# A change to a kernel

A Trainium2 kernel in Tile. Each change is traced through the code before it is run; then its result is given, and at the end why.

## The inputs

The reference program's inputs, by name, type and shape:

~~~text
x: float32 [4, 32, 128, 128]
L0_conv_norm1_w: float32 [1]
L0_conv_norm1_b: float32 [1]
L0_conv_Kcw: float32 [1, 32, 32, 17, 2]
L0_conv_Ksw: float32 [32, 1]
L0_conv_Qcw: float32 [1, 32, 32, 17, 2]
L0_conv_Qsw: float32 [32, 1]
L0_conv_Vcw: float32 [1, 32, 32, 17, 2]
L0_conv_Vsw: float32 [32, 1]
L0_conv_Pcw: float32 [32, 1, 64, 33, 2]
L0_conv_Psw: float32 [1, 32]
L0_conv_attn_w: float32 [1]
L0_conv_attn_b: float32 [1]
L0_conv_norm2_w: float32 [1]
L0_conv_norm2_b: float32 [1]
L0_conv_m0cw: float32 [1, 1, 64, 33, 2]
L0_conv_m0sw: float32 [1, 1]
L0_conv_m1cw: float32 [1, 1, 64, 33, 2]
L0_conv_m1sw: float32 [1, 1]
L0_conv_mon_w: float32 [1]
L0_conv_mon_b: float32 [1]
L1_attn_W1: float32 [256, 16]
L1_attn_b1: float32 [16]
L1_attn_w2: float32 [16, 1]
L1_attn_b2: float32 [1]
L1_ffn_router_w: float32 [128, 8]
L1_ffn_router_b: float32 [8]
L1_ffn_expert_w: float32 [8, 128, 128]
L1_ffn_expert_b: float32 [8, 128]
~~~

## The kernel

This version passes the check below. Parts that the changes do not touch are left out, as marked.

~~~python
import numpy as np
import concourse.bass as bass
import concourse.tile as tile
from concourse import mybir
from concourse.masks import make_identity
F32 = mybir.dt.float32
AF = mybir.ActivationFunctionType
ALU = mybir.AluOpType
AX = mybir.AxisListType
PSUM = bass.MemoryType.PSUM
P = 128
B, T, H, C = 4, 32, 128, 128
NH = 32
KX, KY = 64, 33
# ... lines 15 to 20 left out
NE = 8
IC = 1024
NB = IC // P
# ... lines 24 to 28 left out
def _constants():
# ... lines 30 to 34 left out
    rows = np.concatenate([c, -s, -c], 1)
# ... lines 36 to 47 left out
    p = np.arange(P)
    twice_p = np.where(p[:, None] % 64 == 0, 1.0, 2.0)
    half = [(p[:, None] < 64).astype(np.float64), (p[:, None] >= 64).astype(np.float64)]
    rows_of = np.concatenate([twice_p * half[0], twice_p * half[1], *half], 1)
    same = (p[:, None] % 32 == np.arange(32)[None, :]).astype(np.float64)
    block = (p[:, None] // 32 == np.arange(4)[None, :]).astype(np.float64)
    eye = np.eye(32)
    comb = np.zeros((4, 32, 3, 32))
# ... lines 56 to 60 left out
    of_group = p[:, None] // 4 == np.arange(32)[None, :]
    by_p = np.concatenate(
        [rows, inv_rows, cols1, cols2, *mcol, same, block, twice_p, rows_of, comb.reshape(P, 96), halves, group, of_group / 4],
# ... lines 64 to 67 left out
KR = 64 + KY
NCONST = 192 + 128 + 2 * NX + 3 * KR + 32 + 4 + 1 + 4 + 96 + 64 + P + 32
NM = KX * KY
NK = 13
def _signs():
    groups = []
    a = 0
    for m in GROUP_SIZES:
        s = np.zeros((A + 1, 2**m), np.float32)
# ... lines 77 to 79 left out
        groups.append(s)
        a += m
    groups[0][A] = 1.0
    return np.concatenate(groups, 1)
def _inv_std(nc, small, out, var, eps, nhalf):
    n = out.shape[1]
# ... lines 86 to 98 stand in the diff
            eng = nc.sync if g % 16 == 0 else nc.scalar
            eng.dma_start(out=xt[:, g : g + GI], in_=x[b, g : g + GI].rearrange("t w c -> w t c"))
        return xt
    loaded = load(0)
    cst = const.tile([P, NCONST], F32, name="cst")
    nc.sync.dma_start(out=cst, in_=by_p)
    icols = const.tile([KR, 2, P], F32, name="icols")
    nc.sync.dma_start(out=icols, in_=inv_cols)
    icol, icol_m = icols[: 2 * KY, 0], icols[:, 1]
    at = [0]
    def columns(n):
        at[0] += n
        return cst[:, at[0] - n : at[0]]
    rows = columns(192)
    inv = columns(128)
    cols1, cols2 = columns(NX), columns(NX)
    mcol, mcol_re, mcol_im = columns(KR), columns(KR), columns(KR)
    same, block, twice, rows_of = columns(32), columns(4), columns(1), columns(4)
    comb, halves, group, of_group = columns(96), columns(64), columns(P), columns(32)
# ... lines 118 to 124 stand in the diff
    nc.vector.memset(one_of_8, 0.0)
    nc.vector.memset(one_of_8[:, 7:8], 1.0)
    ones = const.tile([P, P], F32, name="ones")
    nc.vector.memset(ones, 1.0)
    mre, mim, cross = [], [], []
    for n in range(2):
        w = const.tile([KR, 2, KX], F32, name=f"mw{n}")
        nc.vector.memset(w, 0.0)
        m = const.tile([KR, 2, KX], F32, name=f"mm{n}", tag="mm")
# ... lines 134 to 136 left out
        for r in (0, 64):
            for k in (slice(1, 32), slice(33, 64)):
# ... lines 139 to 143 left out
        wi = const.tile([KR, 2, KX], F32, name=f"mi{n}")
        nc.vector.tensor_scalar(wi[:, 0], w[:, 1], -1.0, None, ALU.mult)
        nc.vector.tensor_copy(wi[:, 1], w[:, 1])
        mre.append(w[:, 0])
        mim.append(wi)
    cross = const.tile([KR, KX], F32, name="cross")
    nc.vector.tensor_scalar(cross, mre[1], twice[:KR], None, ALU.mult)
    w_re = const.tile([P, KA, NH], F32, name="w_re")
    w_im = const.tile([P, KA, NH], F32, name="w_im")
    qk = const.tile([NH, NH], F32, name="qk")
    gb = const.tile([P, 2, 2, NM], F32, name="gb")
    hs = const.tile([NH, 4], F32, name="hs")
    nc.scalar.dma_start(out=hs, in_=heads)
    ks, qs, vs, psw = (hs[:, i : i + 1] for i in range(4))
    pv = const.tile([2 * NH, 1], F32, name="pv")
    nc.scalar.dma_start(out=pv[:NH], in_=heads[:, 2:3])
    nc.scalar.dma_start(out=pv[NH:], in_=heads[:, 2:3])
    psw2 = const.tile([2 * NH, 1], F32, name="psw2")
    nc.scalar.dma_start(out=psw2[:NH], in_=heads[:, 3:4])
    nc.scalar.dma_start(out=psw2[NH:], in_=heads[:, 3:4])
    nc.vector.tensor_mul(pv, pv, psw2)
    work = [
        tc.tile_pool(name="l0_grp", bufs=2),
# ... lines 167 to 181 stand in the diff
        out = per_image(name)
        if isinstance(b, float) or b.shape[1] == 1:
            nc.vector.tensor_scalar(out, a, b, None, op)
# ... lines 185 to 187 left out
    def inv_std(name, var, n=T):
        ve, r, t = (one(f"{name}{k}", n) for k in ("_ve", "", "_t"))
        nc.vector.tensor_scalar(ve, var, 1e-5, None, ALU.add)
        nc.scalar.activation(r, ve, AF.Ln)
        nc.scalar.activation(r, r, AF.Exp, scale=-0.5)
# ... lines 193 to 197 left out
    def stats(name, st):
        pk = small.tile([P, 2, T], F32, name="pk", tag="pk")
        sq = small.tile([P, T, 2], F32, name="pk_sq", tag="pk_sq")
        nc.vector.tensor_tensor(pk[:, 0], st[:, :, 1], st[:, :, 4], ALU.add)
        nc.vector.tensor_tensor(pk[:, 1], st[:, :, 2], st[:, :, 5], ALU.add)
        nc.vector.tensor_mul(sq, st[:, :, 1::3], st[:, :, 1::3])
# ... lines 204 to 207 left out
        m = ps.tile([P, 2, T], F32, name="m", tag="wide")
# ... lines 209 to 214 left out
    def forward(images, c1, c2, take, change=None):
        n = c1.shape[1]
        z = grp.tile([P, GI, 192], F32, name="z", tag="z")
        for k in range(0, GI, 2):
            pz = ps.tile([P, 2, 192], F32, name="pz", tag="a")
# ... lines 220 to 224 left out
        for k in range(0, GI, 4):
            px = ps.tile([P, 4, n], F32, name="px", tag="b")
# ... lines 227 to 230 left out
    def forward_rows(images, take):
        z = grp.tile([P, GI, 2, KX], F32, name="zr", tag="z")
        for k in range(0, GI, 4):
            pz = ps.tile([P, 4, P], F32, name="pz4", tag="a")
            for j in range(4):
                nc.tensor.matmul(pz[:, j], images[k + j], rows[:, :P], start=True, stop=True)
            evacuate(z[:, k : k + 4].rearrange("p t r x -> p t (r x)"), pz)
            px = ps.tile([KR, 4, 2, KX], F32, name="px4", tag="b")
            four = slice(k, k + 4)
# ... lines 240 to 243 left out
    def inverse_rows(spec, take):
        for k in range(0, GI, 4):
            pv2 = ps.tile([P, 4, P], F32, name="pv4", tag="a")
            for j in range(4):
                nc.tensor.matmul(pv2[:, j], spec[:, k + j], icol_m, start=True, stop=True)
            v = grp.tile([P, 4, P], F32, name="vr", tag="v", bufs=3)
            evacuate(v, pv2)
            four = ps.tile([P, 4, C], F32, name="four4", tag="b")
            nc.tensor.matmul(four, inv, v, start=True, stop=True)
            take(k, four)
    def inverse(spec, take):
        for k in range(0, GI, 4):
            pv2 = ps.tile([2 * KY, 4, P], F32, name="pv2", tag="a")
            for j in range(4):
                nc.tensor.matmul(pv2[:, j], spec[:, k + j], inv, start=True, stop=True)
            v = grp.tile([2 * KY, 4, P], F32, name="v", tag="v", bufs=3)
            evacuate(v, pv2)
            four = ps.tile([P, 4, C], F32, name="four", tag="b")
# ... lines 262 to 270 stand in the diff
        nc.tensor.matmul(m, matrix, src, start=True, stop=True)
        return m
    def one(name, n=1):
        return small.tile([P, n], F32, name=name, tag=name)
    def image_sums(b, xt):
        rows8 = ps.tile([64, 4, C], F32, name="rows8", tag="wide")
        for g in GROUPS:
            xx2 = grp.tile([P, GI, C], F32, name="xx2", tag="pr", bufs=6)
            nc.scalar.activation(xx2, xt[:, g : g + GI], AF.Square)
            for h in range(2):
                m = g // 4 + h
                for k, src in enumerate((xt[:, 4 * m : 4 * m + 4], xx2[:, 4 * h : 4 * h + 4])):
# ... lines 283 to 289 left out
        ev = grp.tile([64, 4, C], F32, name="ev", tag="v", bufs=3)
        nc.scalar.copy(ev, rows8)
        s12 = ps.tile([P, 2, 512], F32, name="s12", tag="wide")[:, :, :T]
        for j in range(4):
            for k in range(2):
                r = slice(32 * k, 32 * k + 8)
                nc.tensor.matmul(s12[:, k, j::4], ev[r, j], ident[r, r], start=True, stop=True)
        sv = small.tile([P, 2, T], F32, name="sv", tag="pk_sq")
# ... lines 298 to 306 left out
        gr, _ = inv_std("gn_r", gv, 1)
        gs = one("gs")
        nc.vector.tensor_mul(gs, gm, gr)
        both = small.tile([P, 2, 32], F32, name="both", tag="both")
        nc.vector.tensor_scalar(both[:, 0], of_group, gr, None, ALU.mult)
        nc.vector.tensor_scalar(both[:, 1], of_group, gs, -1.0, ALU.mult, ALU.mult)
        by_group = small.tile([P, 2, 32], F32, name="by_group", tag="by_group")
        nc.vector.tensor_copy(by_group, sums("bg", ones, both))
        n = 1 + 2 * KY
        colg = small.tile([P, 2, n], F32, name="colg", tag="colg")
# ... lines 317 to 328 left out
        y12 = small.tile([P, 2, T], F32, name="y12", tag="pk")
# ... lines 330 to 339 left out
        nc.vector.tensor_tensor(yv, my[:, 1], yv, ALU.subtract)
        yr, _ = inv_std("n1_r", yv)
        ysc = scalars(ALU.mult, "n1_s", yr, par[:, N1W : N1W + 1])
# ... lines 343 to 349 stand in the diff
        out = []
        for ri in range(2):
            t = prep.tile([NH, KX, KA], F32, name=f"{name}_{ri}", tag=f"{tag}_{ri}")
            nc.gpsimd.memset(t, 0.0)
            nc.vector.tensor_copy(t[:, 0:16, :], raw[:, 0:16, :, ri])
            nc.vector.tensor_copy(t[:, 48:64, :], raw[:, 16:32, :, ri])
            c0 = prep.tile([NH, KX], F32, name=f"{name}_c0_{ri}", tag=f"c0_{ri}")
            nc.vector.tensor_copy(c0, t[:, :, 0])
            op = ALU.add if ri == 0 else ALU.subtract
            nc.vector.tensor_tensor(t[:, 1:, 0], c0[:, 1:], c0[:, :0:-1], op)
            nc.vector.tensor_scalar(t[:, 1:, 0], t[:, 1:, 0], 0.5, None, ALU.mult)
            if ri == 1:
                nc.vector.memset(t[:, 0:1, 0], 0.0)
            out.append(t)
# ... lines 364 to 368 left out
    t1 = prep.tile([NH, KX, KA], F32, name="t1")
    t2 = prep.tile([NH, KX, KA], F32, name="t2")
    wd = prep.tile([NH, KA, 2, KX], F32, name="wd", tag="wd")
    for part, (a, b, c, d, op) in enumerate(
# ... lines 373 to 376 left out
    ):
# ... lines 378 to 384 left out
        dst = (w_re, w_im)[part]
# ... lines 386 to 405 left out
    def spectra_of_images(b, xt, normed):
        _, colg, m128, ysc = normed
# ... lines 408 to 424 left out
        for part in range(2):
# ... lines 426 to 435 left out
    def value_weights():
# ... lines 437 to 442 left out
        for ri, (b, d, op) in enumerate(
            ((v_re, v_im, ALU.subtract), (v_im, v_re, ALU.add))
        ):
            g = prep.tile([NH, KX, KY], F32, name=f"g{ri}", tag="wd")
            nc.scalar.activation(g, pw[:, :, :, ri], AF.Copy, scale=vs)
# ... lines 448 to 451 left out
            nc.sync.dma_start(out=gd[ri], in_=g.rearrange("n x y -> n (x y)"))
            for k in range(2):
                nc.sync.dma_start(
                    out=gb[:, k, ri],
                    in_=gd[ri, 16 * k : 16 * k + 16].unsqueeze(0).to_broadcast([8, 16, NM]),
                )
    def attention_weights(b, front):
        xx, xm, _ = front
        xs = per_image("xs")
        nc.vector.tensor_copy(xs, xx[:, :, 0])
        xp = ps.tile([P, KA, T], F32, name="xp", tag="wide")
        for y0, n in ((0, 16), (16, 1)):
            nc.scalar.copy(xp[:, y0 : y0 + n], xm[:, y0 : y0 + n])
        tt = [P, T, T]
        so = ps.tile([T, T], F32, name="so", tag="wide")
        xh = per_image("xh")
        nc.vector.tensor_scalar(xh, xs, 0.5, None, ALU.mult)
        for yy in range(KA, 32):
            nc.tensor.matmul(so, xx[:, :, 1 + KY + yy], xx[:, :, 1 + KY + yy], start=yy == KA, stop=False)
        nc.tensor.matmul(so, xh, xs, start=False, stop=True)
        sod = grp.tile([T, T, T], F32, name="sod", tag="pr", bufs=6)
        nc.vector.tensor_tensor(
            sod,
            ident[:T, :T].unsqueeze(2).to_broadcast([T, T, T]),
            so.unsqueeze(1).to_broadcast([T, T, T]),
            ALU.mult,
        )
        sp = ps.tile([P, T, 16], F32, name="sp", tag="b")
        for yy in range(KA):
            xs_p = xp[:, yy].unsqueeze(2).to_broadcast(tt)
            xs_s = xm[:, yy].unsqueeze(2).to_broadcast(tt)
            pa = grp.tile(tt, F32, name="pa", tag="pr", bufs=6)
# ... lines 484 to 493 stand in the diff
                nc.tensor.matmul(
                    sp[32 * j : 32 * j + 32],
                    wt[:, yy],
                    pp[:, :, 16 * h : 16 * h + 16],
                    start=yy == 0,
                    stop=yy == KA - 1,
                )
        spt = grp.tile([P, T, 16], F32, name="spt", tag="v", bufs=3)
        nc.scalar.copy(spt, sp)
        nn = [2 * NH, T, 16]
        sc = ps.tile(nn, F32, name="sc", tag="wide")
# ... lines 505 to 519 left out
        ph = grp.tile(nn, F32, name="ph", tag="pr", bufs=6)
        mx = small.tile([2 * NH, 16], F32, name="mx", tag="mx")
        nc.vector.tensor_reduce(mx, sc.rearrange("n s t -> n t s"), AX.X, ALU.max)
        nc.vector.tensor_tensor(ph, sc, mx.unsqueeze(1).to_broadcast(nn), ALU.subtract)
        nc.scalar.activation(ph, ph, AF.Exp)
        sm = small.tile([2 * NH, 16], F32, name="sm", tag="mx")
        nc.vector.tensor_reduce(sm, ph.rearrange("n s t -> n t s"), AX.X, ALU.add)
        nc.vector.reciprocal(sm, sm)
        nc.vector.tensor_tensor(ph, ph, sm.unsqueeze(1).to_broadcast(nn), ALU.mult)
        prd = dram.tile([2, T, 16, T], F32, name=f"prd_{b}")
        pr = big.tile([P, 4, 2, T], F32, name=f"pr_{b}", tag="prob")
# ... lines 531 to 539 left out
            eng.dma_start(
                out=pr[:, :, k], in_=prd[k].rearrange("(i s) n t -> (s n) i t", i=4)
            )
# ... lines 543 to 554 stand in the diff
        if b + 1 < B:
            loaded = load(b + 1)
        ph, pr = weights
        cp = per_image("cp")
        sel = scalars(ALU.mult, "sel", same, ysc)
        for h in range(2):
            r = slice(32 * h, 32 * h + 32)
            cm = ps.tile([P, T, 16], F32, name="cm", tag="a")
            nc.tensor.matmul(cm, pv[r].to_broadcast([NH, P]), ph[r], start=True, stop=True)
            cd = grp.tile([P, T, 16], F32, name="cd", tag="v", bufs=3)
            nc.vector.tensor_tensor(cd, cm, sel.unsqueeze(2).to_broadcast([P, T, 16]), ALU.mult)
# ... lines 566 to 568 left out
        nc.vector.tensor_add(cp, cp, same)
        bd = small.tile([P, 4, T], F32, name="bd", tag="bd")
        nc.vector.tensor_tensor(
            bd,
            block.unsqueeze(2).to_broadcast([P, 4, T]),
            cp.unsqueeze(1).to_broadcast([P, 4, T]),
            ALU.mult,
        )
        q = big.tile([P, T, C], F32, name=f"q_{b}", tag="q")
        def skips(c0):
            px = ps.tile([P, 4, P], F32, name="pxt", tag="a")
            for k in range(4):
                for j in range(4):
                    nc.tensor.matmul(
                        px[32 * j : 32 * j + 32, k],
                        xt[:, :, c0 + 4 * k + j],
                        ident,
# ... lines 586 to 588 left out
            xq = grp.tile([P, 4, P], F32, name="xq", tag="v", bufs=3)
            for k in range(4):
                g = c0 // 4 + k
                nc.scalar.activation(
# ... lines 593 to 596 left out
                    scale=by_group[:, 0, g : g + 1],
                )
            sk = ps.tile([P, 16, T], F32, name="sk", tag="b")
# ... lines 600 to 603 left out
            nc.scalar.copy(q[:, :, c0 : c0 + 16], sk.rearrange("w c t -> w t c"))
        both = big.tile([P, 2, NM], F32, name=f"rs_{b}", tag="spec")
        rs = both[:, 0].rearrange("p (x y) -> p x y", y=KY)
        at_c = 0
        for x0 in range(0, KX, NK):
            nk = min(NK, KX - x0)
            m = nk * KY
            po = ps.tile([P, NK * KY], F32, name="po", tag="a")[:, :m]
            for i in range(4):
                xb = late.tile([P, 2, NK * KY], F32, name="xb", tag="xb")[:, :, :m]
                for r in range(2):
                    nc.sync.dma_start(
                        out=xb[:, r],
                        in_=xd[8 * i : 8 * i + 8, r, x0 : x0 + nk]
                        .rearrange("s x y -> s (x y)")
                        .unsqueeze(1)
                        .to_broadcast([8, 16, m]),
                    )
                xw = ps.tile([P, 2, 512], F32, name="xw", tag="wide")[:, :, :m]
                for r in range(2):
                    nc.scalar.copy(xw[:, r], xb[:, r])
                for k in range(2):
# ... lines 626 to 635 stand in the diff
                                po[32 * j : 32 * j + 32],
                                pr[:, i, k],
                                u[:, r],
# ... lines 639 to 644 left out
            nc.scalar.copy(rs[:, x0 : x0 + nk].rearrange("p x y -> p (x y)"), po)
        yf = both[:, 1].rearrange("p (t r y) -> p t r y", t=T, r=2)
        for y0 in range(0, KY, 8):
            n = min(8, KY - y0)
            py = ps.tile([P, 8, 2, T], F32, name="py", tag="b")
            for k in range(n):
                for part in range(2):
                    nc.tensor.matmul(
                        py[64 * part : 64 * part + 64, k],
                        rs[:, :, y0 + k],
                        comb[:, 32 * part : 32 * part + 64],
# ... lines 656 to 659 left out
        st = grp.tile([P, T, 6], F32, name="st", tag="st")
        for g in GROUPS:
            def add_p(k, four):
                i = slice(g + k, g + k + 4)
                nc.vector.tensor_tensor(q[:, i], q[:, i], four, ALU.add)
                for t in range(g + k, g + k + 4):
                    nc.vector.bn_stats(st[:, t], q[:, t])
            inverse(yf[:, g : g + GI].rearrange("p t r y -> p t (r y)"), add_p)
        qm, qv = stats("q", st)
        qr, _ = inv_std("q_r", qv)
# ... lines 670 to 672 left out
        r2, _ = inv_std("r2", va)
# ... lines 674 to 681 left out
        def spectra(layer, src):
            spec = big.tile([KR, T, 2, KX], F32, name="spec", tag="spec")
            sq = big.tile([KR, 2, T // 2, 2, KX], F32, name="sqs", tag="yq"[layer])
            shape = [KR, 4, 2, KX]
# ... lines 686 to 691 left out
            for g in GROUPS:
                def weighted(k, px):
                    i = slice(g + k, g + k + 4)
                    part = grp.tile(shape, F32, name="part", tag="part", bufs=2)
# ... lines 696 to 703 left out
        def weighed(name, sq, weights=None):
            s = small.tile([KR, T // 2], F32, name=f"{name}_s", tag=f"{name}_s")
            for k in range(0, T // 2, 8):
                part = sq[:, k : k + 8]
# ... lines 708 to 721 left out
            m = ps.tile([P, T], F32, name="ms", tag="wide")
            for h in range(2):
                k = h + (0 if weights is None else 2)
                by_row = rows_of[:KR, k : k + 1].to_broadcast([KR, P])
# ... lines 726 to 742 left out
        gl = big.tile([P, T, C], F32, name=f"g_{b}", tag="y")
        st = grp.tile([P, T, 6], F32, name="st", tag="st")
        for g in GROUPS:
            def gelu(k, four):
                for j in range(4):
# ... lines 748 to 751 left out
                    nc.scalar.activation(
                        gl[:, t],
                        gl[:, t],
                        AF.Gelu,
                        bias=hb[:, t : t + 1],
                        scale=hs0[:, t : t + 1],
                    )
# ... lines 759 to 771 stand in the diff
        s1 = par[:, S1 : S1 + 1]
        nc.vector.tensor_mul(vc, vc, r1)
        nc.vector.tensor_scalar(vc, vc, s1, 2.0, ALU.mult, ALU.mult)
        nc.vector.tensor_mul(v1, v1, r1)
# ... lines 776 to 779 left out
        rm, _ = inv_std("rm", v1)
        nc.vector.tensor_scalar(rm, rm, par[:, MW : MW + 1], None, ALU.mult)
        c3 = scalars(ALU.mult, "c3", rm, r1)
        c2 = scalars(ALU.mult, "c2", rm, s1)
        cq = scalars(ALU.mult, "cq", ra, qm)
        cg = scalars(ALU.mult, "cg", c2, glm)
        nc.vector.tensor_tensor(cq, cq, cg, ALU.add)
# ... lines 787 to 793 stand in the diff
                nc.scalar.activation(
                    gl[:, t],
                    gl[:, t],
                    AF.Identity,
                    bias=cq[:, t : t + 1],
                    scale=c2[:, t : t + 1],
                )
            nc.gpsimd.tensor_tensor(xr[:, i], xr[:, i], gl[:, i], ALU.add)
            def last(k, four):
                for j in range(4):
                    t = g + k + j
                    nc.vector.scalar_tensor_tensor(
                        xr[:, t], four[:, j], c3[:, t : t + 1], xr[:, t], ALU.mult, ALU.add
# ... lines 807 to 812 stand in the diff
    nc = tc.nc
    nblk = T
    pools = [
# ... lines 816 to 819 left out
        tc.tile_pool(name="l1_ps", bufs=1, space=PSUM),
    ]
    const, keys, work, small, ps = (p.__enter__() for p in pools)
    tc.keep_in_program_order(nc.scalar.preload_act_table_set("natural_log_exp_and_others"))
    ident = const.tile([P, P], F32, name="ident1")
    make_identity(nc, ident)
    par = const.tile([P, NSMALL], F32, name="par1")
    nc.sync.dma_start(out=par, in_=small_row.partition_broadcast(P))
    nhalf = const.tile([P, 1], F32, name="nhalf1")
    nc.vector.memset(nhalf, -0.5)
    wr = const.tile([P, NE], F32, name="wr")
    nc.sync.dma_start(out=wr, in_=router_w)
    we = const.tile([P, NE, C], F32, name="we")
    nc.scalar.dma_start(out=we, in_=expert_w.rearrange("e d c -> d e c"))
    later = const.tile([P, 2, P], F32, name="later")
    nc.gpsimd.memset(later, 1.0)
    nc.gpsimd.affine_select(
# ... lines 837 to 841 left out
        pattern=[[0, 2], [1, P]],
        channel_multiplier=-1,
    )
    rank = const.tile([P, NE], F32, name="rank")
    for e in range(NE):
        nc.vector.memset(rank[:, e : e + 1], float(NE - e))
    centre = const.tile([P, P + 1], F32, name="centre")
    nc.vector.tensor_scalar(centre[:, :P], ident, 1.0 / C, None, ALU.subtract)
    nc.vector.memset(centre[:, P:], 1.0 / C)
    def misc(name):
        return ps.tile([P, 512], F32, name=name, tag="m")
# ... lines 853 to 897 left out
    def norm_pieces(src, dst, nb, beside=True):
        st = small.tile([P, NB, 6], F32, name="st", tag="ln_st", bufs=3)
        mv = small.tile([P, NB, 2], F32, name="mv", tag="ln_mv", bufs=3)
        r = small.tile([P, NB], F32, name="r", tag="ln_r", bufs=3)
        mr = small.tile([P, NB], F32, name="mr", tag="ln_mr", bufs=3)
        engine = nc.gpsimd if beside else nc.vector
# ... lines 904 to 909 left out
        def scale():
# ... lines 911 to 921 left out
        after = [(NONE, 0.6, 0.0, lambda k=k: aggregate(k)) for k in range(0, nb, 4)]
# ... lines 923 to 956 left out
        sums, after = norm_pieces(xc, own_kx, NB, beside)
# ... lines 958 to 962 left out
    def finish(b, i0, nb, att):
# ... lines 964 to 966 left out
        def stat(tag):
            return small.tile([P, NB], F32, name=tag, tag=tag)[:, :nb]
# ... lines 969 to 986 left out
        hot1, hot2, wgt = (
            small.tile([P, NB, NE], F32, name=n, tag=n)[:, :nb] for n in ("hot1", "hot2", "wgt")
        )
        top1, top2, vm, w1 = (stat(n) for n in ("top1", "top2", "vm", "w1"))
        at = {}
# ... lines 992 to 998 left out
        def first():
# ... lines 1000 to 1035 left out
        sums, after = norm_pieces(xc, x2, nb)
# ... lines 1037 to 1061 left out
    live = {}
    def begin(c, beside=True):
        b, i0 = chunks[c]
        if i0 == 0:
            own = (keys.tile([P, nblk, C], F32, name=f"kx_{b}", tag="kx"),) + tuple(
                keys.tile([P, nblk * P], F32, name=f"{n}_{b}", tag=n) for n in ("ke", "kf")
            )
        else:
            own = state[c - 1][0]
        qs, norm, pieces = prepare(b, i0, own, beside)
        state[c] = (own, qs)
        return norm, pieces
    def operands(u, part):
        c, h, _, _, parts = units[u]
# ... lines 1076 to 1082 left out
    def products(u):
        todo = []
# ... lines 1085 to 1097 left out
        for o, _, _, k, q in sorted(todo, key=lambda t: (t[1] > 0, t[2])):
            nc.tensor.matmul(o, k, q, start=True, stop=True)
    def attend(u):
        c, h, _, is_last, parts = units[u]
# ... lines 1102 to 1125 left out
    norm_1, todo = begin(1, beside=False)
# ... lines 1127 to 1129 left out
    end, ended, ending, keeper = first_unit[1] - 1, [], [], []
    with tc.manual_schedule():
        for u in range(len(units) + 4):
            products(u)
            if u < len(units):
                lo = units[u][2]
# ... lines 1136 to 1139 left out
            if 0 <= u - 1 < len(units):
                v = u - 1
                lo = units[v][2]
# ... lines 1143 to 1149 left out
            if u < len(units):
                lo = units[u][2]
                r = live[u, "r"]
                nc.scalar.activation(r[:, :, lo:], r[:, :, lo:], AF.Exp, scale=-1.0)
            if 0 <= u - 2 < len(units):
                c, h, lo, _, parts = units[u - 2]
                e = live[u - 2, "e"]
                nc.scalar.activation(e[:, lo:], e[:, lo:], AF.Exp)
                if parts[0][0] >= chunks[c][1] + h * QB:
                    own = e[:, lo : lo + len(parts) * P].rearrange("p (k c) -> p k c", c=P)
                    nc.gpsimd.tensor_tensor(own, own, later[:, : len(parts)], ALU.mult)
            if 0 <= u - 4 < len(units):
                attend(u - 4)
                c, h, _, is_last, _ = units[u - 4]
# ... lines 1164 to 1168 left out
            if starts and u >= starts[0][0] and not todo:
                _, c, end = starts.pop(0)
                todo = sum(begin(c), [])
# ... lines 1172 to 1174 left out
            queues = sorted(ended, key=lambda p: len(p) <= 2 * NB)
            queues.insert(0 if hurry else 2, todo)
            pe, dve, pool = False, 0.0, 0.0
            for pieces in queues:
                while pieces:
                    kind, t_dve, t_pool, piece = pieces[0]
# ... lines 1181 to 1265 left out
~~~

## The check

Each version is built for the chip and then run in the instruction-level simulator with its race detector on. The run must end, and the outputs must be finite and agree with the reference within bounds. A version can fail by a data race, a semaphore race, a deadlock, NaN or inf, wrong values, a read of memory that it has not written, or a refusal by the build. The simulator fills memory that was never written with NaN and refuses most reads of bytes that still belong to an earlier tile. Tile gives a tile its slot at its first write; tiles of one tag take their slots in the order in which the code first writes them, while other ready work may be reordered; a deadlock over slots is found when the kernel is built. The race detector takes semaphore waits and drains, with what follows from them, as order. Queue order serves between TensorE's matmuls and transposes, except in the row-tile case below; on another engine it does not order a compute instruction's write after an earlier compute instruction's read, whatever the distance. It also counts as data races, when nothing orders them, two engines on one PSUM bank and 32-partition quadrant, reads included; two matmuls from different row tiles of one tiling mode into one bank and quadrant; and two Pool instructions in which different Q7 cores both read or both write the same 16 partitions, the cores being counted from each operand's start partition. A wait on an engine's compute instruction covers its earlier compute instructions. Most reads of SBUF or PSUM bytes last written under another tensor's name are refused, padding included.

## Change 1, to the kernel above

~~~diff
--- before.py
+++ after.py
@@ -86,13 +86,379 @@
     ve = small.tile([P, n], F32, name="ve", tag=f"ve{n}")
     nc.vector.tensor_scalar(ve, var, eps, None, ALU.add)
     nc.gpsimd.tensor_tensor(out, ve, nhalf.to_broadcast([P, n]), ALU.pow)
+def _rearranged(ids, pattern, sizes):
+    def groups(side):
+        out, inside = [], False
+        for tok in side.replace("(", " ( ").replace(")", " ) ").split():
+            if tok in "()":
+                inside = tok == "("
+                if inside:
+                    out.append([])
+            elif inside:
+                out[-1].append(tok)
+            else:
+                out.append([tok])
+        return out
+    left, right = (groups(side) for side in pattern.split("->"))
+    size = dict(sizes)
+    for names, n in zip(left, ids.shape):
+        known = int(np.prod([size[a] for a in names if a in size]))
+        for a in names:
+            if a not in size:
+                size[a] = n // known
+    flat = [a for names in left for a in names]
+    ids = ids.reshape([size[a] for a in flat])
+    ids = ids.transpose([flat.index(a) for names in right for a in names])
+    return ids.reshape([int(np.prod([size[a] for a in names])) for names in right])
+class _View:
+    def __init__(self, tile, part, ids, steps=()):
+        self.tile, self.part, self.ids, self.steps = tile, part, ids, steps
+    @property
+    def shape(self):
+        return [self.part[1] - self.part[0], *self.ids.shape]
+    def _view(self, ids, step, part=None):
+        return _View(self.tile, part or self.part, ids, self.steps + (step,))
+    def __getitem__(self, at):
+        if self.ids is None:
+            return self._view(None, ("__getitem__", (at,), {}))
+        rows, *rest = at if isinstance(at, tuple) else (at,)
+        lo, hi, _ = rows.indices(self.part[1] - self.part[0])
+        part = (self.part[0] + lo, self.part[0] + hi)
+        return self._view(self.ids[tuple(rest)], ("__getitem__", (at,), {}), part)
+    def rearrange(self, pattern, **sizes):
+        ids = self.ids
+        if ids is not None:
+            ids = _rearranged(ids[None], pattern, sizes)[0]
+        return self._view(ids, ("rearrange", (pattern,), sizes))
+    def unsqueeze(self, axis):
+        ids = self.ids if self.ids is None else np.expand_dims(self.ids, axis - 1)
+        return self._view(ids, ("unsqueeze", (axis,), {}))
+    def to_broadcast(self, shape):
+        ids = self.ids if self.ids is None else np.broadcast_to(self.ids, shape[1:])
+        return self._view(ids, ("to_broadcast", (shape,), {}))
+    def get(self):
+        v = self.tile.get()
+        for name, args, kw in self.steps:
+            v = getattr(v, name)(*args, **kw)
+        return v
+    def places(self):
+        if self.ids is None:
+            return np.zeros(1, int)
+        ids = self.ids[tuple(slice(None) if s else slice(0, 1) for s in self.ids.strides)]
+        return np.unique(ids // 512) if self.tile.space == "psum" else ids.ravel()
+    def rows(self):
+        return (0, P) if self.ids is None or self.tile.space == "psum" else self.part
+class _Tile:
+    def __init__(self, ring, space, n, make):
+        self.ring, self.space, self.make, self.real = ring, space, make, None
+        self.uses, self.readers, self.writer = [], [], np.full((4, n), -1)
+    def get(self):
+        if self.real is None:
+            self.real = self.make()
+        return self.real
+class _Ring:
+    def __init__(self, n):
+        self.n, self.free, self.held, self.queues = n, [0.0] * n, {}, {}
+    def allows(self, tile, first):
+        stage = tile.stage
+        if not self.free or self.queues[stage][0] is not tile:
+            return False
+        if stage == first or stage == min(s for s, q in self.queues.items() if q):
+            return True
+        others = sum(n for s, n in self.held.items() if s != first)
+        return others < (self.n if self.n < 3 else self.n // 2 + 1) - (self.n < 3)
+class _Pool:
+    def __init__(self, pool, space, bufs):
+        self.pool, self.space, self.bufs, self.rings = pool, space, bufs, {}
+    def tile(self, shape, dtype, name, tag=None, bufs=None):
+        ring = self.rings.setdefault(tag or name, _Ring(bufs or self.bufs))
+        kw = {k: v for k, v in (("tag", tag), ("bufs", bufs)) if v is not None}
+        def make():
+            return self.pool.tile(shape, dtype, name=name, **kw)
+        if self.space == "dram":
+            return _View(_Tile(ring, "dram", 1, make), (0, P), None)
+        ids = np.arange(int(np.prod(shape[1:]))).reshape(shape[1:])
+        n = -(-ids.size // 512) if self.space == "psum" else ids.size
+        return _View(_Tile(ring, self.space, n, make), (0, shape[0]), ids)
+class _Op:
+    def __init__(self, n, ways):
+        self.n, self.ways, self.deps, self.users = n, ways, {}, []
+        self.stage = 0
+        self.start = self.end = None
+class _Engine:
+    def __init__(self, work, name):
+        self.work, self.name = work, name
+    def __getattr__(self, op):
+        return lambda *args, **kw: self.work.either((self.name, op, args, kw))
+TABLES = {AF.Ln: "log", AF.Exp: "log", AF.Gelu: "gelu"}
+class Work:
+    ENGINES = ("tensor", "vector", "scalar", "gpsimd", "sync")
+    def __init__(self, tc):
+        self.tc, self.nc, self.ops, self.stage = tc, tc.nc, [], 0
+        for name in self.ENGINES:
+            setattr(self, name, _Engine(self, name))
+    def pool(self, pool, space="sbuf", bufs=1):
+        return _Pool(pool, space, bufs)
+    def either(self, *ways):
+        op = _Op(len(self.ops), ways)
+        op.stage = self.stage
+        self.ops.append(op)
+        out, ins = set(), {}
+        for _, name, args, kw in ways:
+            to = kw["out"] if "out" in kw else args[0]
+            for v in (*args, *kw.values()):
+                if isinstance(v, _View):
+                    ins[id(v)] = v
+            out.add(id(to))
+        kinds = {w[0] for w in ways}
+        for key, v in ins.items():
+            t, q = v.tile, slice(v.rows()[0] // 32, -(-v.rows()[1] // 32))
+            ids = v.places()
+            if not t.uses or t.uses[-1] is not op:
+                t.uses.append(op)
+            before = np.unique(t.writer[q][:, ids])
+            for w in before[before >= 0]:
+                same = {k[0] for k in self.ops[w].ways} == kinds == {"tensor"}
+                self._after(op, self.ops[w], key not in out or not same)
+            if key in out:
+                hit = np.zeros(t.writer.shape, bool)
+                hit[q, ids] = True
+                left = []
+                for reader, rq, rids in t.readers:
+                    if reader is not op and hit[rq][:, rids].any():
+                        self._after(op, reader, False)
+                    if not hit[rq][:, rids].all():
+                        left.append((reader, rq, rids))
+                t.readers = left
+                t.writer[q, ids] = op.n
+            else:
+                t.readers.append((op, q, ids))
+        return op
+    @staticmethod
+    def _after(op, other, data):
+        if other is not op:
+            op.deps[other] = op.deps.get(other, False) or data
+    def give(self, op, way=0):
+        engine, name, args, kw = op.ways[way]
+        got = lambda v: v.get() if isinstance(v, _View) else v
+        f = getattr(getattr(self.nc, engine), name)
+        return f(*(got(v) for v in args), **{k: got(v) for k, v in kw.items()})
+    def flush(self):
+        tiles = {}
+        for op in self.ops:
+            ins = self.give(op, op.n % len(op.ways))
+            if op.ways[0][1] == "preload_act_table_set":
+                self.tc.keep_in_program_order(ins)
+            for t in self._tiles(op):
+                tiles[id(t)] = t
+        for t in tiles.values():
+            t.uses, t.readers = [], []
+            t.writer[:] = -1
+        self.ops = []
+    @staticmethod
+    def _tiles(op):
+        tiles = {}
+        for _, _, args, kw in op.ways:
+            for v in (*args, *kw.values()):
+                if isinstance(v, _View):
+                    tiles[id(v.tile)] = v.tile
+        return tiles.values()
+    @staticmethod
+    def _size(v):
+        return int(np.prod(v.shape[1:]))
+    def cost(self, way):
+        engine, name, args, kw = way
+        if name == "dma_start":
+            return 450.0 if engine == "sync" else 150.0, False
+        sb = lambda v: not isinstance(v, _View) or v.tile.space == "sbuf"
+        tensors = [v for v in (*args, *kw.values()) if hasattr(v, "shape")]
+        n = self._size(tensors[0])
+        ins = [v for v in tensors[1:] if self._size(v) > 1 or self._size(tensors[0]) == 1]
+        if engine == "scalar":
+            return (370.0 if "scale" in kw and hasattr(kw["scale"], "shape") else 200.0) + 0.834 * n, False
+        if engine == "gpsimd":
+            if name == "memset":
+                return 100.0 + 0.9 * n, False
+            return 170.0 + 2.15 * n, True
+        n = max(self._size(v) for v in tensors)
+        two = name in ("tensor_tensor", "tensor_mul", "tensor_add", "scalar_tensor_tensor")
+        if name == "memset":
+            return 60.0 + 0.5 * n, False
+        if name == "bn_stats":
+            return 280.0, False
+        if two:
+            full = [v for v in tensors[1:] if self._size(v) == self._size(tensors[0])]
+            locked = len(full) > 1 and all(sb(v) for v in full)
+        else:
+            locked = name in ("tensor_copy", "tensor_scalar") and all(sb(v) for v in tensors)
+            if locked:
+                return 120.0 + 0.55 * n, True
+        return 145.0 + (70.0 if name.startswith("scalar") else 0.0) + 1.04 * n, locked
+    def plan(self, rank):
+        ops = self.ops
+        for op in ops:
+            op.left = len(op.deps)
+            for d in op.deps:
+                d.users.append(op)
+            op.costs = [(0.0, False) if w[0] == "tensor" else self.cost(w) for w in op.ways]
+        rings, tiles = {}, {}
+        for op in ops:
+            op.new = None
+            for t in self._tiles(op):
+                if id(t) not in tiles:
+                    tiles[id(t)] = t
+                    t.todo = len(t.uses)
+                    rings[id(t.ring)] = t.ring
+                    t.stage = op.stage
+                    if t.real is not None:
+                        t.ring.free.pop()
+                        t.ring.held[t.stage] = t.ring.held.get(t.stage, 0) + 1
+                    else:
+                        op.new = t
+                        t.ring.queues.setdefault(t.stage, []).append(t)
+        todo = {}
+        for op in ops:
+            todo[op.stage] = todo.get(op.stage, 0) + 1
+        rank(ops)
+        ready = {e: [] for e in self.ENGINES}
+        free = dict.fromkeys(self.ENGINES, 0.0)
+        port = {"vector": 0.0, "gpsimd": 0.0}
+        pe = {"mode": None, "tiles": {}, "drain": 0.0}
+        table = ["log"]
+        order = []
+        def enter(op, at):
+            op.ready = at
+            for k, w in enumerate(op.ways):
+                ready[w[0]].append((op, k))
+        def ready_at(op):
+            at = 0.0
+            for d, data in op.deps.items():
+                if not data and d.engine == "tensor" == op.ways[0][0]:
+                    at = max(at, d.start)
+                elif not data and d.engine == op.ways[0][0] and len(op.ways) == 1:
+                    at = max(at, d.start)
+                else:
+                    at = max(at, d.end + 60.0)
+            return at
+        def begin(op, k):
+            e, name, args, kw = op.ways[k]
+            at = max(op.ready, free[e])
+            if op.new is not None:
+                if not op.new.ring.allows(op.new, min(todo)):
+                    return None
+                at = max(at, min(op.new.ring.free))
+            if e in port and (op.costs[k][1] or e == "gpsimd"):
+                at = max(at, port["gpsimd" if e == "vector" else "vector"])
+            return at
+        def run(op, k, at):
+            e, name, args, kw = op.ways[k]
+            op.engine, op.way = e, k
+            if op.new is not None:
+                ring = op.new.ring
+                ring.free.remove(min(ring.free))
+                ring.queues[op.stage].pop(0)
+                ring.held[op.stage] = ring.held.get(op.stage, 0) + 1
+            if e == "tensor":
+                out, st, mv = args[:3]
+                n, m = self._size(mv), self._size(st)
+                if name == "transpose":
+                    n, m = m, n
+                rows = st.part if isinstance(st, _View) else (0, st.shape[0])
+                cls = lambda x: 32 if x <= 32 else 64 if x <= 64 else P
+                mode = (cls(rows[1] - rows[0]), cls(m))
+                where = (rows[0] // 32, out.part[0] // 32)
+                if pe["mode"] != mode:
+                    at = max(at, pe["drain"]) + 100.0
+                    pe["mode"], pe["tiles"] = mode, {}
+                if mode == (P, P):
+                    at = max(at, pe["tiles"].get(0, 0.0))
+                    took = 2 * max(0.835 * n, 110.0 if m > 64 else 64.0)
+                    pe["tiles"][0] = at + took
+                    free[e] = at + took
+                else:
+                    at = max(at, pe["tiles"].get(where, 0.0))
+                    took = 2 * (max(0.835 * n, 60.0) + (105.0 if n > 200 else 63.0))
+                    pe["tiles"][where] = at + took
+                    free[e] = at + 14.0
+                pe["drain"] = max(pe["drain"], at + took)
+                op.start, op.end = at, at + took + 110.0
+            else:
+                took, locked = op.costs[k]
+                if e == "scalar" and len(args) > 2 and TABLES.get(args[2], table[0]) != table[0]:
+                    table[0] = TABLES[args[2]]
+                    at += 1283.0
+                op.start, op.end = at, at + took
+                free[e] = op.end
+                if e in port and (locked or e == "gpsimd"):
+                    port[e] = op.end
+                if name == "dma_start":
+                    v = next(v for v in (kw["out"], kw["in_"]) if isinstance(v, _View) and v.ids is not None)
+                    op.end = max(op.end, dma[0]) + 4.0 * self._size(v) * (v.part[1] - v.part[0]) / 190
+                    dma[0] = op.end
+                    op.end += 2000.0
+            order.append((op.start, len(order), op))
+            for e2 in {w[0] for w in op.ways}:
+                ready[e2] = [r for r in ready[e2] if r[0] is not op]
+            for t in self._tiles(op):
+                t.todo -= 1
+                if t.todo == 0:
+                    t.ring.held[t.stage] -= 1
+                    t.ring.free.append(max(u.end for u in t.uses) + 60.0)
+            todo[op.stage] -= 1
+            if not todo[op.stage]:
+                del todo[op.stage]
+            for u in op.users:
+                u.left -= 1
+                if u.left == 0:
+                    enter(u, ready_at(u))
+        dma = [0.0]
+        for op in ops:
+            if not op.left:
+                enter(op, 0.0)
+        for _ in ops:
+            best = None
+            for e in self.ENGINES:
+                soon = [(b, r) for r in ready[e] if (b := begin(*r)) is not None]
+                if not soon:
+                    continue
+                first = min(b for b, _ in soon)
+                b, r = min(
+                    (x for x in soon if x[0] <= first + 20.0), key=lambda x: (x[1][0].rank, x[0])
+                )
+                if best is None or b < best[0]:
+                    best = (b, r)
+            assert best is not None, "no operation can begin"
+            run(*best[1], best[0])
+        self.length = max(op.end for op in ops)
+        now = "log"
+        with self.tc.manual_schedule():
+            for _, _, op in sorted(order, key=lambda x: x[:2]):
+                args = op.ways[op.way][2]
+                if op.engine == "scalar" and len(args) > 2:
+                    want = TABLES.get(args[2], now)
+                    if want != now and want == "log":
+                        self.nc.scalar.preload_act_table_set("natural_log_exp_and_others")
+                    now = want
+                self.give(op, op.way)
+        self.ops = []
+def _to_end(ops):
+    for op in reversed(ops):
+        own = {"tensor": 300.0, "sync": 4000.0}.get(op.ways[0][0], op.costs[0][0])
+        op.path = own + 60.0 + max((u.path for u in op.users), default=0.0)
+        op.rank = -op.path
+def _as_given(ops):
+    for op in ops:
+        op.rank = op.n
 def layer0(
     tc, x, kcw, qcw, vcw, pcw, modes_w, modes_m, heads, small_row, by_p, inv_cols, dram, x1
 ):
-    nc = tc.nc
+    nc = Work(tc)
     pools = [tc.tile_pool(name="l0_const", bufs=1), tc.tile_pool(name="l0_ps", bufs=2, space=PSUM)]
     pools.append(tc.tile_pool(name="l0_x", bufs=2))
-    const, ps, images = (p.__enter__() for p in pools)
+    const, ps, images = (
+        nc.pool(p.__enter__(), *kind) for p, kind in zip(pools, ((), ("psum", 2), ("sbuf", 2)))
+    )
+    dram = nc.pool(dram, "dram")
     def load(b):
         xt = images.tile([P, T, C], F32, name=f"x_{b}", tag="x")
         for g in range(0, T, GI):
@@ -118,7 +484,7 @@
     par = const.tile([P, NSMALL], F32, name="par")
     nc.sync.dma_start(out=par, in_=small_row.partition_broadcast(P))
     ident = const.tile([P, P], F32, name="ident")
-    make_identity(nc, ident)
+    make_identity(tc.nc, ident.get())
     mean_w = const.tile([P, P], F32, name="mean_w")
     nc.vector.memset(mean_w, 0.5 / P)
     one_of_8 = const.tile([P, 39], F32, name="one_of_8")
@@ -167,15 +533,10 @@
         tc.tile_pool(name="l0_small", bufs=1),
         tc.tile_pool(name="l0_modes", bufs=1),
     ]
-    grp, small, modes = (p.__enter__() for p in work)
+    grp, small, modes = (nc.pool(p.__enter__(), "sbuf", n) for p, n in zip(work, (2, 1, 1)))
     pools += work
-    flip = [0]
     def evacuate(out, in_):
-        flip[0] = (flip[0] + 1) % 3
-        if flip[0]:
-            nc.scalar.copy(out, in_)
-        else:
-            nc.vector.tensor_copy(out, in_)
+        nc.either(("scalar", "copy", (out, in_), {}), ("vector", "tensor_copy", (out, in_), {}))
     def per_image(name):
         return small.tile([P, T], F32, name=name, tag=name)
     def scalars(op, name, a, b):
@@ -262,9 +623,7 @@
             for j in range(4):
                 nc.tensor.matmul(four[:, j], v[:, j], icol, start=True, stop=True)
             take(k, four)
-    def logarithms():
-        tc.keep_in_program_order(nc.scalar.preload_act_table_set("natural_log_exp_and_others"))
-    logarithms()
+    nc.scalar.preload_act_table_set("natural_log_exp_and_others")
     GROUPS = range(0, T, GI)
     def sums(name, matrix, src):
         m = ps.tile(list(src.shape), F32, name=name, tag="wide")
@@ -343,7 +702,7 @@
         return by_group, colg, m128, ysc
     normed = image_sums(0, loaded)
     prep_pool = tc.tile_pool(name="l0_prep", bufs=1)
-    prep = prep_pool.__enter__()
+    prep = nc.pool(prep_pool.__enter__())
     def padded(src, name, tag):
         raw = prep.tile([NH, 32, KA, 2], F32, name=f"{name}_raw", tag="raw", bufs=2)
         nc.sync.dma_start(out=raw, in_=src)
@@ -484,10 +843,10 @@
             pb = grp.tile(tt, F32, name="pb", tag="pr", bufs=6)
             for k, t in enumerate((pa, pb)):
                 other = xm[:, k * KA + yy].unsqueeze(1).to_broadcast(tt)
-                if k == 0 or yy % 3 == 2:
-                    nc.vector.tensor_tensor(t, xs_p, other, ALU.mult)
-                else:
-                    nc.gpsimd.tensor_tensor(t, xs_s, other, ALU.mult)
+                nc.either(
+                    ("vector", "tensor_tensor", (t, xs_p, other, ALU.mult), {}),
+                    ("gpsimd", "tensor_tensor", (t, xs_s, other, ALU.mult), {}),
+                )
             for j, (wt, pp, h) in enumerate(
                 (w, p, h) for w, p in ((w_re, pa), (w_im, pb)) for h in range(2)
             ):
@@ -543,12 +902,14 @@
         return ph, pr
     front = spectra_of_images(0, loaded, normed)
     value_weights()
+    nc.flush()
     prep_pool.__exit__(None, None, None)
     work = [tc.tile_pool(name="l0_big", bufs=1), tc.tile_pool(name="l0_xb", bufs=3)]
-    big, late = (p.__enter__() for p in work)
+    big, late = (nc.pool(p.__enter__(), "sbuf", n) for p, n in zip(work, (1, 3)))
     pools += work
     weights = attention_weights(0, front)
     for b in range(B):
+        nc.stage = 2 * b + 1
         xt = loaded
         by_group, _, _, ysc = normed
         xd = front[2]
@@ -626,10 +987,10 @@
                     for ri in range(2):
                         u = grp.tile([P, 2, NK * KY], F32, name="u", tag="pr", bufs=6)[:, :, :m]
                         gk = gb[:, k, ri, x0 * KY : x0 * KY + m].unsqueeze(1).to_broadcast([P, 2, m])
-                        if (2 * k + ri + 4 * i) % 8 in (1, 4, 6):
-                            nc.gpsimd.tensor_tensor(u, xb, gk, ALU.mult)
-                        else:
-                            nc.vector.tensor_tensor(u, xw, gk, ALU.mult)
+                        nc.either(
+                            ("vector", "tensor_tensor", (u, xw, gk, ALU.mult), {}),
+                            ("gpsimd", "tensor_tensor", (u, xb, gk, ALU.mult), {}),
+                        )
                         for r in range(2):
                             j = 2 * ri + r
                             nc.tensor.matmul(
@@ -759,13 +1120,16 @@
                     nc.vector.bn_stats(st[:, t], gl[:, t])
             inverse_rows(spec[:, g : g + GI].rearrange("p t r x -> p t (r x)"), gelu)
             add_attention(g)
-        logarithms()
         if b + 1 < B:
+            nc.stage = 2 * b + 2
             normed = image_sums(b + 1, loaded)
+            nc.stage = 2 * b + 1
         glm, glv = stats("gl", st)
         spec, sq = spectra(1, gl)
         if b + 1 < B:
+            nc.stage = 2 * b + 2
             front = spectra_of_images(b + 1, loaded, normed)
+            nc.stage = 2 * b + 1
         v1 = weighed("v1", sq[:, 0])
         vc = weighed("vc", sq[:, 1], cross)
         r1, _ = inv_std("r1", v1)
@@ -787,7 +1151,9 @@
         nc.vector.tensor_scalar(cq, cq, -1.0, par[:, AB : AB + 1], ALU.mult, ALU.add)
         nc.vector.tensor_scalar(cq, cq, par[:, MB : MB + 1], None, ALU.add)
         if b + 1 < B:
+            nc.stage = 2 * b + 2
             weights = attention_weights(b + 1, front)
+            nc.stage = 2 * b + 1
         for g in GROUPS:
             i = slice(g, g + GI)
             for t in range(g, g + GI):
@@ -807,6 +1173,7 @@
                     )
             inverse_rows(spec[:, i].rearrange("p t r x -> p t (r x)"), last)
             nc.sync.dma_start(out=x1[b, i].rearrange("t w c -> w t c"), in_=xr[:, i])
+    nc.plan(_as_given)
     for p in reversed(pools):
         p.__exit__(None, None, None)
 def layer1(tc, x1, w1t_in, signs, vec17, expert_w, expert_b, router_w, small_row, out):
~~~

### Trace

1. Hunks in order.
 - Hunk 1 adds `_rearranged`, `_View`, `_Tile`, `_Ring`, `_Pool`, `_Op`, `_Engine`, `Work`, `_to_end` and `_as_given`. `layer0` takes `nc = Work(tc)` and wraps pools `const` (1), `ps` (2), `images` (2) and `dram`.
 - Hunk 2 is `make_identity(tc.nc, ident.get())`.
 - Hunk 3 wraps `grp` 2, `small` 1, `modes` 1; `evacuate` offers scalar or vector.
 - Hunk 4 records the table preload directly.
 - Hunk 5 wraps `prep`.
 - Hunk 6 lets `pa`/`pb` be made on vector or gpsimd.
 - Hunk 7 adds `nc.flush()`, wraps `big` and `late`, and sets `nc.stage`.
 - Hunk 8 lets `u` be made on vector or gpsimd.
 - Hunks 9 to 11 set stages, drop `logarithms()` and call `nc.plan(_as_given)`.
 No shapes or bufs change.

2. Deferred allocation: can a tile get the wrong pool, tag or bufs? `make` calls `self.pool.tile(shape, dtype, name=name, **kw)` with the recorded tag and bufs. Without a tag the original passed only `name=f"mw{n}"` in a loop with bufs 1, and both `w` tiles live on through `mre`; the default tag therefore comes from the name, and the wrapper keeps the name. The ring key `tag or name` agrees. `prep` tiles are made inside `flush`, which stands before `prep_pool.__exit__`. `big` and `late` open after it, and `plan` runs before the remaining pools close. All real tiles are created while their pool is open.

3. View arithmetic. `xp[:, yy].unsqueeze(2).to_broadcast([P, 32, 32])`: ids have shape [32], then [32,1], then [32,32]; the stride-0 axis is cut in `places`. `both[:, 1].rearrange("p (t r y) -> p t r y", t=32, r=2)`: 2112 // 64 = 33 = KY. `ids[None]` stands in for p with size 1, and `[0]` removes it. `c0[:, :0:-1]` indexes ids with a negative step, which numpy takes. `pv[:NH]` gives `ids[()]`, an array. Views of DRAM have `ids` None; every method handles that, and `cost` returns for `dma_start` before `shape` is needed. `get` replays the same calls on the real tile.

4. Does the recorder miss a dependency? `either` takes as output `out` or `args[0]`; everything else counts as a read. In `tensor_mul(pv, pv, psw2)` one object is both, counted as a write, but the earlier writer is still fetched by `before` and readers by `t.readers`. For `t[:, 1:, 0]` used as two view objects, one is a reader and one a writer of the same op; `_after` skips the op itself. An instruction with a second output would be missed; none is printed, and the left-out lines cannot be judged. Semaphores come from Tile in any case, so the recorder only has to produce a sensible order.

5. PSUM order. Places are banks, and `rows` gives (0, P), so every matmul into a bank depends on the last one there. For `sp`, yy=0, yy=8 and yy=16 each issue j=0..3 in recorded order; start and stop flags stay in sequence. An alien matmul can fall between them only in another tile, thus another bank. For `s12`, k=0 uses rows 0 to 7 and bank 0, k=1 uses rows 32 to 39 and bank 1, so row tiles do not meet in a bank. `cm` for h=0 and h=1 are separate tiles; a slot reused waits for its readers. The Trainium skill's PSUM page warns that different row tiles are not able to access the same PSUM bank at the same time; that case does not arise here.

6. The alternatives on Pool. The same page says GpSimd has no PSUM access. Way 2 of hunk 6 reads `xs_s` and `other`, both from `xm`, which the old code already read on gpsimd, and writes `t`, tag "pr" in `grp`. Way 2 of hunk 8 reads `xb` (late, SBUF) and `gb`. The vector ways read one PSUM input each, `xp` or `xw`, beside one SBUF input, which is legal. All start at partition 0, so Pool cores keep to their own partitions. If every `u` of one `i` goes to gpsimd, `xw` is written and never read, which harms nothing.

7. Is the planned order legal for slots? `begin` gives a new tile a start no earlier than `min(ring.free)`, and `free` receives `max(u.end for u in t.uses) + 60.0` only at `t.todo == 0`. Sorting by `op.start`, then index, puts every accessor of the released tile before the newcomer. A dependent's start is at least the start of what it depends on, and its index is higher, so data order holds too. Inside `manual_schedule` one total order serves all engines; a wait on an earlier entry cannot close a cycle.

8. Could the planner itself stop at `"no operation can begin"`? The riskiest ring is "wide", n=2, since `xp` and `so` must be alive together: `sod` heads the "pr" queue before `pa`, needs `so`, and `xp` lives through the loop. In stage 0 at time 0, `xp` (scalar copy of a real `xm`) starts; then `so` becomes queue head and starts on tensor from real `xx`. Stage 1's `xw` needs an `xb` DMA, more than 2000 ns later. Both slots are gone first.

9. Middle trip, stage 1 first, stage 2 attending. Stage 2 gets two wide slots once stage 1's wide queue is empty. Stage 3's `xw` is allowed only with `others < 1`; with `xp` held by stage 2, others is 1, so it is refused. An `xw` taken before `xp` would still need `xd` written and read back by DMA, later than `xm`; and its four `u` fit in "pr" (`others < 4`), so it could release. With first = 2 the count would omit stage 2's `xp`, but `so` is ready with `xp` and stage 1 still has its tail to run. A stall looks improbable, though no line forbids it outright.

10. Other rings. "pr" leaves 2 of 6 for the first stage: `sod` and, in turn, `pa` and `pb`, then `ph`. "a": `po` takes one; stage 3's head is `cm`, which waits for `ph`, so nothing later in stage 3 squats there. "v" leaves one. Single-slot rings admit a later stage only when no earlier stage has queued tiles. `pr_{b+1}` waits for `pr_b`, whose readers are in stage 2b+1. In the last trip b=3 no stage 8 is made.

11. Flushed tiles. `flush` clears `uses`, `readers` and `writer`; in `plan` a tile with `real` set pops one free slot and returns it at its last use. Constants stay written before the plan in program order. The identity is emitted earlier still, directly to Tile, which tracks it.

12. Activation tables. The preload in `flush` is kept in order. In `plan`, after a Gelu, a wanted Ln or Exp gives `want != now and want == "log"`, which emits the preload just before the op. Moved Ln/Exp between Gelus cost loads, not values; the ScalarE page says the compiler places a needed load before each activation.

13. Weighing: no certain fault on the printed lines. The residual risks are a planner stall in step 9 and a second output in unseen lines. The riskiest new access is the reuse of "wide" slots across stages, closed by `at = max(at, min(op.new.ring.free))` with Tile's own waits. The forecast is a pass.

Verdict before the run: it passes the check (chance of passing: 76 in 100).

### Result

The version deadlocked.

~~~text
DeadlockException: Deadlock detected!
Tile x_2_618 (needed by I-619, InstDMACopy from kernel.py::245) is waiting for a slot of tag 'x' of pool 'l0_x' (bufs=2); all of that tag's slots are held by x_0_84, x_1_598.
Tile xb_643 (needed by I-644, InstDMACopy from kernel.py::245) is waiting for a slot of tag 'xb' (without tag= or offset=, a tile's tag is its name) of pool 'l0_xb' (bufs=3); all of that tag's slots are held by xb_614, xb_627, xb_634.
If the tiles on a line above must be live at the same time, raise bufs= for their tag or give some of them another tag.
  line 1614, in kernel: with tile.TileContext(nc) as tc, tc.tile_pool(
~~~

## Trying a fix

The message has `x_2_618` waiting while `x_0_84` and `x_1_598` hold both slots, and `xb_643` waiting behind `xb_614`, `xb_627` and `xb_634`. Both waiting instructions are DMA copies. In `plan`, only a tile's first recorded operation gets `op.new`, the only thing that consults `allows` and `ring.free`. `load` fills `xt` with four DMAs on disjoint columns, and `xb` is filled by two, r=0 and r=1. `either` finds no overlap between them, so the later ones have no edge to the first. While the first DMA of `x_2` waits for `x_0`, a sibling starts without a slot, and its `get` creates the tile 20 numbers after `x_1`. `_Op` and `begin` in hunk 1 set this off. Every operation on a planned tile must follow its slot-taking operation. Recording this in `either` covers every ring, multi-bank PSUM tiles and split `z` tiles included.

~~~diff
--- before.py
+++ after.py
@@ -216,4 +216,6 @@
             ids = v.places()
             if not t.uses or t.uses[-1] is not op:
+                if t.uses and t.real is None:
+                    op.deps.setdefault(t.uses[0], None)
                 t.uses.append(op)
             before = np.unique(t.writer[q][:, ids])
@@ -334,5 +336,7 @@
             at = 0.0
             for d, data in op.deps.items():
-                if not data and d.engine == "tensor" == op.ways[0][0]:
+                if data is None:
+                    at = max(at, d.start)
+                elif not data and d.engine == "tensor" == op.ways[0][0]:
                     at = max(at, d.start)
                 elif not data and d.engine == op.ways[0][0] and len(op.ways) == 1:
~~~

Each sibling now starts no earlier than the slot-taking operation and follows it in `order`, so no tile becomes real before its predecessor's last use. The edge only compares starts, and `_after` still upgrades it when data overlaps. Counts and space are unchanged. The new risk is the planner: slots taken unchecked may have hidden a stall, most likely on "wide" with two slots, which would end in "no operation can begin". Left-out lines may also need two such tiles. A pass is more likely than not. Chance of passing: 75 in 100.

The patched version passed the check.

The run confirms that the patched build no longer deadlocks and that the planner finds an operation for every turn; the patched version was not run on a chip. The two edits were tested only together. The patch cures the fault and keeps the change's planner, tags and bufs. It gives up only that a later part of a tile might open the slot before its recorded first part. The forecast's remark on left-out lines needing two "wide" tiles was a guess.

## Why change 1 failed

The rule that decides the case is that Tile gives a slot at the real first write, whichever operation makes it, and that `manual_schedule` keeps the emitted order. The first half is the check's slot rule; the second is read from how `plan` uses that block, and the deadlock agrees with it. The planner's reservation is therefore sound only if the operation that reserves is also the first one emitted. Before the change, the lines were protected by program order: each later load was written after the last uses of the older image, and no planner stood ahead of Tile's own allocation.

On a chip. The build stops while the instructions are being ordered, so no program exists and nothing reaches a chip.

The trace in hindsight. Step 7 went wrong. It quoted `min(ring.free)` and concluded that every accessor of the released tile stands before "the newcomer", assuming that the operation carrying `op.new` is the first of its tile to be emitted. Nothing printed in the failing version enforces that. Running `load(2)` by hand, second group on `nc.scalar`, would have shown an operation with `op.new` None and an empty `deps`. Its remark that a wait on an earlier entry cannot close a cycle is true but does not cover this case: a slot wait points to a release that is later in that order.

Step 4 asked about missed dependencies, but looked only at in-place operands and second outputs, and settled for a "sensible order". Step 13 repeats step 7's closure. Step 9 shares the hole: the refusal of `xw` holds back only the recorded first write, while the `r` = 1 copy into the other bank of `xw` passes no slot test. Steps 8 to 10 sought a stall inside the planner; the passing run shows none in the patched version. The rings `x` and `xb`, whose tiles have several independent first writers, were not examined.

To carry over. When a change adds its own scheduler over Tile slots, check that every access of a tile, disjoint partial writes included, is ordered after the one operation at which the scheduler reserves the slot. Trace a tile filled by several DMAs through the dependency recorder and the slot test by hand.
